# A change to a kernel

A Trainium2 kernel in raw Bass. Each change is traced through the code before it is run; then its result is given, and at the end why.

## The inputs

From the reference program:

~~~python
kernel_name = 'mk_seq_preln_d1_jaxref_r4_102af7'
~~~

The reference program's inputs, by name, type and shape:

~~~text
L0_attn_x: float32 [8, 512, 256]
L0_attn_qkv_w: float32 [768, 256]
L0_attn_out_w: float32 [256, 256]
L0_ffn_w1_w: float32 [1024, 256]
L0_ffn_w1_s: float32 [1024]
L0_ffn_w2_w: float32 [1024, 256]
L0_ffn_w2_s: float32 [1024]
L0_ffn_h1_w: float32 [1024, 1024]
L0_ffn_h1_s: float32 [1024]
L0_ffn_h2_w: float32 [1024, 1024]
L0_ffn_h2_s: float32 [1024]
L0_ffn_w3_w: float32 [256, 1024]
L0_ffn_w3_s: float32 [256]
~~~

## The kernel

This version passes the check below. Parts that the changes do not touch are left out, as marked.

~~~python
import concourse.bass as bass
from concourse import mybir
from contextlib import ExitStack
F32 = mybir.dt.float32
F32R = mybir.dt.float32r
U16 = mybir.dt.uint16
I32 = mybir.dt.int32
ALU = mybir.AluOpType
ACT = mybir.ActivationFunctionType
AX = mybir.AxisListType
P = 128
NB, SEQ, EMB = 8, 512, 256
HEADS, HD = 16, 16
HID = 1024
NT = SEQ // P
NF = EMB // P
NH = HID // P
HPT = P // HD
# ... lines 19 to 25 stand in the diff
LATER = UNITS - GROUPS
FAR = UNITS - 2 * GROUPS
KEYS = 2 * P
COLS = KEYS + NGLOB
# ... lines 30 to 40 stand in the diff
W_H2 = W_H1 + NH * HID
W_DN = W_H2 + NH * HID
W_COLS = W_DN + NH * EMB
# ... lines 44 to 51 stand in the diff
FFN_TILES = GATED + DEEP
HALVES = 2 * UNITS
B6_USES = 1 + 2 * NT
DOWN_BANKS = (3, 7, 4, 5)
B6_PROJECTED = (2, 4, 6, 8)
def tile_at(n, lag):
    i, rest = divmod(n - lag, GROUPS)
    return i if rest == 0 and 0 <= i < NT else None
# ... lines 60 to 66 stand in the diff
        def sem(name):
            return ctx.enter_context(nc.semaphore(name))
        base = (nc.sbuf_base + 31) // 32 * 32
        arena_bytes = (nc.sbuf_usable_end - base) // 32 * 32 - 64
        ctx.enter_context(nc.sbuf_tensor("arena", [P, arena_bytes // 4], F32))
        used = [base]
        def sb(name, shape, dt=F32, at=None):
            size = 4
            for n in shape[1:]:
                size *= n
            if at is None:
                at = used[0]
                used[0] = (at + size + 31) // 32 * 32
                assert used[0] <= base + arena_bytes, (name, used[0] - base, arena_bytes)
            return nc.alloc_sbuf_tensor_at(name, shape, dt, offset=at)
        W = sb("W", [P, W_COLS], F32R)
        a_at = used[0]
        a_hi = sb("a_hi", [P, NH, SEQ], F32R)
        a_lo = sb("a_lo", [P, NH, SEQ], F32R)
        b_at = used[0]
        b_hi = sb("b_hi", [P, NH, SEQ], F32R)
        b_lo = sb("b_lo", [P, NH, SEQ], F32R)
        scratch = [a_at]
        def in_a(name, shape):
            at = scratch[0]
# ... lines 92 to 96 left out
            return sb(name, shape, at=at)
        Sm = in_a("Sm", [P, SM_RING, UH, COLS])
        PT = in_a("PT", [P, 2, 2, UH, P])
        PgT = in_a("PgT", [UH * NGLOB, 2, P])
        junk = in_a("junk", [P, CHECK])
        Qs = sb("Qs", [P, PAIRS, SEQ], F32R, at=b_at)
        Ks = sb("Ks", [P, PAIRS, SEQ], F32R, at=b_at + PAIRS * SEQ * 4)
        split_at = used[0]
        x2_hi = sb("x2_hi", [P, NF, SEQ], F32R)
        x2_lo = sb("x2_lo", [P, NF, SEQ], F32R)
        split = sb("split", [P, 4, SEQ], F32R, at=split_at)
        x_in = sb("x_in", [P, NT, EMB])
        x_res = sb("x_res", [P, NT, EMB])
        featT = sb("featT", [P, NF, SEQ])
        q = sb("q", [P, NF, SEQ])
        k = sb("k", [P, NF, SEQ])
        v = sb("v", [P, NT, EMB])
        xn = sb("xn", [P, NT, EMB])
        rot = xn[:, :, :].rearrange("p (r t) e -> p r (t e)", r=2)
        silu = xn
        Vg = sb("Vg", [UH * NGLOB, EMB])
# ... lines 118 to 126 stand in the diff
        mv1 = sb("mv1", [P, NT, 2])
        ve1 = sb("ve1", [P, NT])
        rstd1 = sb("rstd1", [P, NT])
        bn2 = sb("bn2", [P, NT, 6])
        mv2 = sb("mv2", [P, NT, 2])
        ve2 = sb("ve2", [P, NT])
        rstd2 = sb("rstd2", [P, NT])
# ... lines 134 to 140 left out
        scales = sb("scales", [P, 4, NH])
        s3 = sb("s3", [P, EMB])
        cos_sin = sb("cos_sin", [P, 2, SEQ])
        msk = sb("msk", [P, 2, KEYS])
        consts = sb("consts", [P, small.shape[1]])
        at = 0
        ident = consts[:, at:at + P]
        at += P
        headmask = consts[:, at:at + HPT]
        at += HPT
        even_odd = consts[:, at:at + 2]
        at += 2
# ... lines 153 to 159 left out
        bank = [ctx.enter_context(nc.psum_tensor(f"bank{i}", [P, 512], F32)) for i in range(8)]
# ... lines 161 to 185 left out
        down_done = sem("down_done")
        down_scaled = sem("down_scaled")
        y_done = sem("y_done")
# ... lines 189 to 202 stand in the diff
        pg_done = sem("pg_done")
        cur_turned = sem("cur_turned")
        prev_turned = sem("prev_turned")
        glob_turned = sem("glob_turned")
        cur_kept = sem("cur_kept")
        prev_kept = sem("prev_kept")
        glob_kept = sem("glob_kept")
# ... lines 210 to 215 left out
        mv2_done = sem("mv2_done")
        ve2_done = sem("ve2_done")
        rstd2_done = sem("rstd2_done")
        xn2_done = sem("xn2_done")
# ... lines 220 to 228 left out
        def at_round(b, per, n):
            return b * per + n
# ... lines 231 to 233 left out
        def _(sp):
            def load_x(b):
                sp.dma_start(x_in[:, :, :], x_v[b]).then_inc(x_loaded, 16)
            def store_y(b):
                for t in range(NT):
                    sp.wait_ge(y_done, at_round(b, NT, t + 1))
                    sp.dma_start(out_v[b, t], x_res[:, t, :]).then_inc(y_stored, 16)
            def next_x(b):
                sp.wait_ge(x1_done, at_round(b, NT, NT))
                load_x(b + 1)
            def save_split(b, f):
# ... lines 245 to 264 stand in the diff
            sp.dma_start(cos_sin[:, :, :], rope).then_inc(attn_loaded, 16)
            sp.dma_start(msk[:, :, :], mask).then_inc(attn_loaded, 16)
            sp.dma_start(out_w[:, :, :], outT).then_inc(attn_loaded, 16)
            sp.dma_start(scales[:, :, :], ffn_s).then_inc(attn_loaded, 16)
            sp.dma_start(s3[:, :], s3row.broadcast_to([P, EMB])).then_inc(attn_loaded, 16)
            def save_weights(n):
                c0, c1 = W_PARTS[n]
                sp.dma_start(w_scratch[:, c0:c1], ffn_w[:, c0:c1]).then_inc(scratch_written[n], 16)
            save_weights(0)
# ... lines 274 to 281 stand in the diff
                sp.wait_ge(scratch_written[n], 16)
                sp.dma_start(W[:, c0:c1].bitcast(F32), w_scratch[:, c0:c1]).then_inc(w_loaded[n], 16)
            sp.wait_ge(low_found, 1)
# ... lines 285 to 300 stand in the diff
        @block.tensor
        def _(pe):
            def ln1_transposes(b):
                for t in range(NT):
                    pe.wait_ge(xn1_done, at_round(b, NT, t + 1))
                    for f in range(NF):
                        mm = nc.tensor.transpose(bank[4 + f][:, t * P:(t + 1) * P],
                                                 xn[:, t, f * P:(f + 1) * P], ident)
                        if t == NT - 1:
                            mm.then_inc(ln1_turned, 1)
            def qk_projection(b):
                pe.wait_ge(xnT_done, at_round(b, NF, NF))
                for n in range(2 * NF):
                    f, kind = n // 2, n % 2
                    col = kind * EMB + f * P
                    for kk in range(NF):
                        mm = nc.tensor.matmul(bank[[6, 7, 4, 5][n]][:, :], qkv_w[:, kk, col:col + P],
                                              featT[:, kk, :], start=(kk == 0), stop=(kk == NF - 1))
                    mm.then_inc(qk_done, 1)
            def v_projection(b):
                for t in range(NT):
                    pe.wait_ge(rot_done, at_round(b, 2 * NF, t + 1))
                    for kk in range(NF):
                        mm = nc.tensor.matmul(bank[[6, 7, 4, 5][t]][:, 0:EMB], featT[:, kk, t * P:(t + 1) * P],
# ... lines 325 to 329 left out
            def down_tile(b, t, number, general):
                for kk in range(NH):
                    for part, h in enumerate((a_hi, a_lo)):
# ... lines 333 to 336 left out
                        mm = nc.tensor.matmul(bank[number][:, 0:EMB], lhsT, rhs,
                                              start=(kk == 0 and part == 0), stop=(kk == NH - 1 and part == 1))
                mm.then_inc(down_done, 1)
            def out_projection(b, i):
                pe.wait_ge(b6_free, at_round(b, B6_USES, B6_PROJECTED[i] - 1))
                pe.wait_ge(pv_kept, at_round(b, NT, i + 1))
                for f in range(NF):
                    mm = nc.tensor.matmul(bank[6][:, 0:EMB], featT[:, f, i * P:(i + 1) * P], out_w[:, f, :],
                                          start=(f == 0), stop=(f == NF - 1))
                mm.then_inc(o_done, 1)
            def ln2_transposes(b, i):
                pe.wait_ge(b6_free, at_round(b, B6_USES, B6_PROJECTED[i]))
                pe.wait_ge(xn2_done, at_round(b, NT, i + 1))
                for f in range(NF):
                    mm = nc.tensor.transpose(bank[6][:, f * P:(f + 1) * P], xn[:, i, f * P:(f + 1) * P], ident)
                mm.then_inc(ln2_turned, 1)
            def attention(b, general=None):
                first = general is None
                def global_scores():
                    pe.wait_ge(kg_done, at_round(b, 1, 1))
                    pe.wait_ge(vg_kept, at_round(b, 1, 1))
                    for i in range(2):
                        for f in range(NF):
                            col = (i * NF + f) * HPT * NGLOB
                            mm = nc.tensor.matmul(bank[6][:, col:col + HPT * NGLOB],
                                                  q[:, f, (i + 2) * P:(i + 3) * P],
                                                  Kg[:, f, :, :].rearrange("p h j -> p (h j)"), start=True, stop=True)
# ... lines 364 to 372 stand in the diff
                        if hs >= 3:
                            pe.wait_ge(s_free, at_round(b, HALVES, hs - 2))
                        for c2 in range(2):
                            rows = slice(half * PARTS * HD, (half + 1) * PARTS * HD)
                            pair = g * UH // 2 + c2
                            mm = nc.tensor.matmul(bank[hs % 3][:, c2 * KEYS + lo:(c2 + 1) * KEYS],
                                                  Qs[rows, pair, i * P:(i + 1) * P],
                                                  Ks[rows, pair, i * P + lo - P:(i + 1) * P], start=True, stop=True)
                        mm.then_inc(s_done, 1)
                def transposes(n):
                    i = n // GROUPS
                    pe.wait_ge(norm_done, at_round(b, UNITS, n + 1))
                    if n:
                        pe.wait_ge(cur_kept, at_round(b, UNITS, n))
                    else:
                        pe.wait_ge(v_kept, at_round(b, NT, NT))
                        if not first:
                            pe.wait_ge(y_done, at_round(b, NT, 0))
                    for c in range(UH):
                        mm = nc.tensor.transpose(bank[5][:, c * P:(c + 1) * P], Sm[:, n % SM_RING, c, P:KEYS], ident)
# ... lines 393 to 395 left out
                    m = n - GROUPS
# ... lines 397 to 404 left out
                    if m:
                        pe.wait_ge(glob_kept, at_round(b, FAR, m))
                    pe.wait_ge(pg_done, at_round(b, FAR, m + 1))
                    nc.tensor.transpose(bank[3][0:UH * NGLOB, 0:P], Pg[:, n % SM_RING, :], ident)\
                        .then_inc(glob_turned, 1)
                def weighted_values(n):
                    i, g = n // GROUPS, n % GROUPS
                    f = g * UH // HPT
                    pe.wait_ge(cur_kept, at_round(b, UNITS, n + 1))
                    if i:
                        pe.wait_ge(prev_kept, at_round(b, LATER, n - GROUPS + 1))
                        if i > 1:
                            pe.wait_ge(glob_kept, at_round(b, FAR, n - 2 * GROUPS + 1))
# ... lines 418 to 449 left out
            def ffn_tile(out, w_at, width, m, h_hi, h_lo, tiles, general, wait=None):
                for kk in range(tiles):
# ... lines 452 to 456 left out
                    for part, h in enumerate((h_hi, h_lo)):
                        rhs = h[:, kk, :].bitcast(F32) if general else h[:, kk, :]
                        mm = nc.tensor.matmul(out, lhsT, rhs, start=(kk == 0 and part == 0),
                                              stop=(kk == tiles - 1 and part == 1))
                return mm
            def gated_tile(b, s, general):
                half, m = s // NH, s % NH
                if s == 0:
                    pe.wait_ge(s_free, at_round(b, HALVES, HALVES))
                    pe.wait_ge(glob_kept, at_round(b, FAR, FAR))
# ... lines 467 to 471 left out
                for u in range(2):
                    mm = ffn_tile(bank[s % 4][:, u * HALF:(u + 1) * HALF], W_UP + u * NF * HID, HID, m,
# ... lines 474 to 476 left out
            def ffn_hidden(b, general, last):
# ... lines 478 to 481 left out
                        between[s]()
                    gated_tile(b, s, general)
                for layer, (w_at, h_hi, h_lo) in enumerate(((W_H1, a_hi, a_lo), (W_H2, b_hi, b_lo))):
# ... lines 485 to 493 stand in the diff
                            def wait(kk, before=before):
                                if kk >= NH - 4:
                                    pe.wait_ge(ffn_free, at_round(b, FFN_TILES, before - NH + kk + 1))
                        ffn_tile(bank[m % 4][:, :], w_at, HID, m, h_hi, h_lo, NH, general, wait)\
                            .then_inc(deep_done, 1)
                if not last:
# ... lines 500 to 507 left out
            def rounds(general):
# ... lines 509 to 515 left out
                for t in range(NT):
                    down_tile(NB - 1, t, DOWN_BANKS[t], general)
# ... lines 518 to 522 left out
        def _(act):
            def keep_xnT(b):
                for f in range(NF):
                    act.wait_ge(ln1_turned, at_round(b, NF, f + 1))
                    nc.scalar.copy(featT[:, f, :], bank[4 + f][:, :]).then_inc(xnT_done, 1)
            def split_hi(b, n):
# ... lines 529 to 538 stand in the diff
                    nc.scalar.copy(v[:, t, :], bank[[6, 7, 4, 5][t]][:, 0:EMB]).then_inc(v_kept, 1)
            def keep_even_heads(b, i):
                act.wait_ge(pv_done, at_round(b, UNITS, GROUPS * (i + 1)))
                nc.scalar.activation(featT[:, :, i * P:(i + 1) * P],
                                     bank[7][:, :].rearrange("p (f s q) -> p f s q", f=NF, s=2)[:, :, 0, :],
                                     ACT.Copy, scale=even_odd[:, 0:1]).then_inc(pv_even_kept, 1)
# ... lines 545 to 561 stand in the diff
                    act.wait_ge(prev_turned, at_round(b, LATER, n - GROUPS + 1))
# ... lines 563 to 568 stand in the diff
                    if (i := tile_at(n, SPLIT_LAG)) is not None:
                        keep_x2hi(b, i)
                    if n < UNITS:
                        exponentials(n)
                    if GROUPS <= n - T_LAG < UNITS:
                        keep_prev(n - T_LAG)
                    if first and n >= STEPS - CHECKS:
                        check_weights(n - (STEPS - CHECKS))
            def check_weights(n):
                c1 = (n + 1) * CHECK
                part = [c1 <= end for _, end in W_PARTS].index(True)
                act.wait_ge(w_loaded[part], 16)
                if n:
                    act.wait_ge(low_summed, n)
                nc.scalar.activation(junk[:, :], W[:, c1 - CHECK:c1].bitcast(U16)[:, 0:2 * CHECK:2], ACT.Copy,
                                     accum_out=low_sum[:, n:n + 1]).then_inc(low_summed, 1)
            def ffn_hidden(b, last):
                def up_hi(s):
                    half, m = s // NH, s % NH
                    act.wait_ge(mul_done, at_round(b, GATED, s + 1))
                    nc.scalar.copy(a_hi[:, m, half * HALF:(half + 1) * HALF], bank[s % 4][:, HALF:SEQ])\
# ... lines 590 to 592 left out
                for s in range(GATED):
# ... lines 594 to 596 left out
                    nc.scalar.activation(silu[:, s % 2, :], bank[s % 4][:, 0:HALF], ACT.Silu,
                                         scale=scales[:, 0, s % NH:s % NH + 1]).then_inc(silu_done, 1)
# ... lines 599 to 601 left out
                        keep_x2hi(b, NT - 1)
                up_hi(GATED - 1)
                for n in range(DEEP):
                    layer, m = n // NH, n % NH
# ... lines 606 to 618 stand in the diff
            keep_xnT(0)
            for n in range(2 * NF):
                split_hi(0, n)
            keep_v(0)
# ... lines 623 to 630 left out
        def _(dve):
            def ln1_stats(b, t):
                if t == 0:
                    dve.wait_ge(x_loaded, at_round(b, 16, 16))
                nc.vector.bn_stats(bn1[:, t, :], x_in[:, t, :]).then_inc(bn1_done, 1)
                dve.wait_ge(bn1_done, at_round(b, NT, t + 1))
                dve.nop(nofuse=True)
                nc.vector.bn_aggr(mv1[:, t, :], bn1[:, t, :]).then_inc(mv1_done, 1)
            def ln1_apply(b, t):
                dve.wait_ge(rstd1_done, at_round(b, NT, t + 1))
                nc.vector.tensor_scalar(xn[:, t, :], x_in[:, t, :], mv1[:, t, 0:1], rstd1[:, t:t + 1],
                                        ALU.subtract, ALU.mult).then_inc(xn1_done, 1)
            def rope(b, n):
                src = bank[[6, 7, 4, 5][n]]
                dst = (q, k)[n % 2][:, n // 2, :]
                dve.wait_ge(qk_done, at_round(b, 2 * NF, n + 1))
                if n >= 2:
                    dve.wait_ge(rope_done, at_round(b, 2 * NF, n - 1))
                nc.vector.tensor_tensor(dst, src[:, :], cos_sin[:, 0, :], ALU.mult).then_inc(cos_done, 1)
                nc.vector.stream_shuffle(rot[:, n % 2, :], src[:, :], [p ^ 1 for p in range(32)])\
                    .then_inc(rot_done, 1)
# ... lines 652 to 659 stand in the diff
                    Vg[:, :].rearrange("p (f c d) -> p f c d", f=NF, c=UH),
                    bank[6][0:UH * NGLOB, 0:EMB].rearrange("p (f c d) -> p f c d", f=NF, c=UH),
                    vg_mask.unsqueeze(1).unsqueeze(3).broadcast_to([UH * NGLOB, NF, UH, P // UH]), ALU.mult)\
                    .then_inc(vg_kept, 1)
            def global_keys(b):
                dve.wait_ge(rope_done, at_round(b, 2 * NF, 2 * NF))
                nc.vector.tensor_tensor(
                    Kg[:, :, :, :], k[:, :, 0:NGLOB].unsqueeze(2).broadcast_to([P, NF, HPT, NGLOB]),
                    headmask.unsqueeze(1).unsqueeze(3).broadcast_to([P, NF, HPT, NGLOB]), ALU.mult).then_inc(kg_done, 1)
            def finish_y(b, t, number):
                ps = bank[number][:, 0:EMB]
                dve.wait_ge(down_done, at_round(b, NT, t + 1))
                nc.vector.tensor_tensor(ps, ps, s3[:, :], ALU.mult).then_inc(down_scaled, 1)
                dve.wait_ge(down_scaled, at_round(b, NT, t + 1))
                nc.vector.tensor_tensor(x_res[:, t, :], x_res[:, t, :], ps, ALU.add).then_inc(y_done, 1)
            def keep_odd_heads(b, i):
                dve.wait_ge(pv_even_kept, at_round(b, NT, i + 1))
                dst = featT[:, :, i * P:(i + 1) * P]
                nc.vector.scalar_tensor_tensor(
                    dst, bank[7][:, :].rearrange("p (f s q) -> p f s q", f=NF, s=2)[:, :, 1, :],
                    even_odd[:, 1:2], dst, ALU.mult, ALU.add).then_inc(pv_kept, 1)
            def residual(b, i):
# ... lines 682 to 684 left out
                nc.vector.tensor_tensor(x_res[:, i, :], x_in[:, i, :], bank[6][:, 0:EMB], ALU.add)\
                    .then_inc(b6_free, 1)
                dve.wait_ge(b6_free, at_round(b, B6_USES, B6_PROJECTED[i]))
                nc.vector.bn_stats(bn2[:, i, :], x_res[:, i, :]).then_inc(x1_done, 1)
# ... lines 689 to 698 stand in the diff
                    x2_lo[:, :, i * P:(i + 1) * P], bank[6][:, 0:EMB].rearrange("p (f q) -> p f q", f=NF),
                    x2_hi[:, :, i * P:(i + 1) * P].bitcast(F32), ALU.subtract).then_inc(b6_free, 1)
            def attention(b, first):
                def global_scores():
                    dve.wait_ge(g_done, at_round(b, 1, 1))
# ... lines 704 to 713 stand in the diff
                    if n >= SM_RING:
                        m = n - SM_RING
                        if m < GROUPS:
                            dve.wait_ge(cur_turned, at_round(b, UNITS, m + 1))
                        else:
                            dve.wait_ge(prev_turned, at_round(b, LATER, m - GROUPS + 1))
                    if n == 2 * GROUPS:
                        dve.wait_ge(gs_done, at_round(b, 1, 1))
                    if i > 1:
                        nc.vector.tensor_copy(buf[:, :, KEYS:COLS], Gs[:, i - 2, g * UH:(g + 1) * UH, :])
                    for half in range(2):
                        hs = 2 * n + half
                        dve.wait_ge(s_done, at_round(b, HALVES, hs + 1))
                        dve.nop(nofuse=True)
                        for c2 in range(2):
                            c = 2 * c2 + half
                            h = g * UH + c
# ... lines 731 to 741 stand in the diff
                    nc.vector.reciprocal(rinv[:, r, :], rowsum[:, r, :]).then_inc(rinv_done, 1)
                def keep_cur(n):
                    dve.wait_ge(cur_turned, at_round(b, UNITS, n + 1))
                    if n >= 2:
# ... lines 746 to 760 stand in the diff
                        inverse_sums(n - 1)
                    if 0 <= n - T_LAG < UNITS:
# ... lines 763 to 769 stand in the diff
                    low_bits()
            def low_bits():
                dve.wait_ge(low_summed, CHECKS)
                nc.vector.tensor_reduce(low_all[:, :], low_sum[:, :], AX.X, ALU.max).then_inc(low_found, 1)
                dve.wait_ge(low_moved, 16)
                nc.vector.tensor_reduce(low_max[:, :], low_row[:, :], AX.X, ALU.max).then_inc(low_found, 1)
                dve.wait_ge(low_found, 2)
                nc.vector.tensor_scalar(low_int[:, :], low_max[:, :], 0.0, None, ALU.is_gt).then_inc(low_ready, 1)
            def ffn_hidden(b, last):
                def up_lo(s):
                    half, m = s // NH, s % NH
                    cols = slice(half * HALF, (half + 1) * HALF)
                    dve.wait_ge(uphi_done, at_round(b, GATED, s + 1))
                    nc.vector.tensor_tensor(a_lo[:, m, cols], bank[s % 4][:, HALF:SEQ],
                                            a_hi[:, m, cols].bitcast(F32), ALU.subtract).then_inc(ffn_free, 1)
                keep_odd_heads(b, NT - 1)
                keep_x2lo(b, NT - 2)
                for s in range(GATED):
                    up = bank[s % 4][:, HALF:SEQ]
                    dve.wait_ge(silu_done, at_round(b, GATED, s + 1))
                    nc.vector.scalar_tensor_tensor(up, up, scales[:, 1, s % NH:s % NH + 1], silu[:, s % 2, :],
# ... lines 791 to 797 stand in the diff
                for n in range(DEEP):
                    layer, m = n // NH, n % NH
                    h_hi, h_lo = ((b_hi, b_lo), (a_hi, a_lo))[layer]
                    dve.wait_ge(gelu_done, at_round(b, DEEP, n + 1))
# ... lines 802 to 815 stand in the diff
            for t in range(NT):
                ln1_stats(0, t)
            for t in range(NT):
                ln1_apply(0, t)
            dve.wait_ge(attn_loaded, 16 * N_CONST)
            for n in range(2 * NF):
                rope(0, n)
            for n in range(2 * NF):
                split_lo(0, n)
# ... lines 825 to 833 left out
            for t in range(NT):
                finish_y(NB - 1, t, DOWN_BANKS[t])
        @block.gpsimd
        def _(pool):
            def rsqrt(b, t, mv, ve, rstd, stats, ve_done, done):
                pool.wait_ge(stats, at_round(b, NT, t + 1))
                pool.nop(nofuse=True)
                nc.gpsimd.tensor_scalar(ve[:, t:t + 1], mv[:, t, 1:2], LN_EPS, None, ALU.add).then_inc(ve_done, 1)
                pool.wait_ge(ve_done, at_round(b, NT, t + 1))
                nc.gpsimd.tensor_tensor(rstd[:, t:t + 1], ve[:, t:t + 1], minus_half, ALU.pow).then_inc(done, 1)
            def ln1(b):
                for t in range(NT):
                    rsqrt(b, t, mv1, ve1, rstd1, mv1_done, ve1_done, rstd1_done)
            def rope(b):
                for n in range(2 * NF):
                    dst = (q, k)[n % 2][:, n // 2, :]
                    pool.wait_ge(rot_done, at_round(b, 2 * NF, n + 1))
                    nc.gpsimd.tensor_tensor(rot[:, n % 2, :], rot[:, n % 2, :], cos_sin[:, 1, :], ALU.mult)\
                        .then_inc(sin_done, 1)
# ... lines 853 to 858 stand in the diff
                    c0, c1 = (0 if i else P), KEYS
                    pool.wait_ge(rinv_done, at_round(b, UNITS, n + 1))
                    if i > 1:
                        nc.gpsimd.tensor_tensor(
                            Pg[:, n % SM_RING, :].rearrange("p (c j) -> p c j", j=NGLOB),
                            Sm[:, n % SM_RING, :, KEYS:COLS],
                            rinv[:, r, :].unsqueeze(2).broadcast_to([P, UH, NGLOB]), ALU.mult).then_inc(pg_done, 1)
                    rows = Sm[:, n % SM_RING, :, c0:c1]
# ... lines 867 to 875 stand in the diff
            attention(0)
            with pool.Fori(1, NB) as b:
                ln1(b)
                rope(b)
                attention(b)
def rope_tables(np):
    inv_freq = (np.float32(1.0) / np.float32(10000.0)
                ** (np.arange(0, HD, 2, dtype=np.float32) / np.float32(HD))).astype(np.float32)
    freqs = np.outer(np.arange(SEQ, dtype=np.float32), inv_freq).astype(np.float32)
    emb = np.concatenate([freqs, freqs], -1)
    sign = np.where(np.arange(HD) % 2 == 0, -1.0, 1.0).astype(np.float32)
    cos = np.tile(np.cos(emb).T, (HPT, 1))
    sin = np.tile((np.sin(emb) * sign).T, (HPT, 1))
# ... lines 889 to 899 stand in the diff
    pick[:NGLOB] = np.tile(np.eye(NGLOB, dtype=np.float32), (1, UH))
    vg = np.zeros((P, UH), np.float32)
    vg[:UH * NGLOB] = np.arange(UH * NGLOB)[:, None] // NGLOB == np.arange(UH)[None, :]
    small = np.concatenate([np.eye(P, dtype=np.float32), headmask, even_odd,
                            minus_half, pick, vg], 1).astype(np.float32)
    return np.ascontiguousarray(window), np.ascontiguousarray(small)
def kernel(**inputs):
    import numpy as np
    import concourse.bacc as bacc
    from concourse.bass_utils import run_bass_kernel_spmd
    given = {n: np.asarray(a) for n, a in inputs.items()}
    def tiled(a):
        return np.ascontiguousarray(a.reshape(-1, P, a.shape[-1]).transpose(1, 0, 2))
    heads = np.arange(HEADS).reshape(NF, 2, UH).transpose(0, 2, 1).reshape(-1)
    order = (heads[:, None] * HD + np.arange(HD)[None, :]).reshape(-1)
    qkv = given["L0_attn_qkv_w"]
    qkv = np.concatenate([qkv[:2 * EMB], qkv[2 * EMB:][order]], 0)
    ffn_w = np.concatenate([tiled(given[f"L0_ffn_{n}_w"].T).reshape(P, -1) for n in ("w1", "w2", "h1", "h2", "w3")], 1)
    ffn_s = np.stack([given[f"L0_ffn_{n}_s"].reshape(NH, P).T for n in ("w1", "w2", "h1", "h2")], 1)
    window, small = masks(np)
    arrays = {
        "x": given["L0_attn_x"], "qkvT": tiled(qkv.T), "outT": tiled(given["L0_attn_out_w"].T[order]),
        "ffn_w": ffn_w, "ffn_s": ffn_s, "s3row": given["L0_ffn_w3_s"].reshape(1, EMB),
        "rope": rope_tables(np), "mask": window, "small": small,
# ... lines 924 to 933 left out
~~~

## The check

Each version is built for the chip and then run in the instruction-level simulator with its race detector on. The run must end, and the outputs must be finite and agree with the reference within bounds. A version can fail by a data race, a semaphore race, a deadlock, NaN or inf, wrong values, a read of memory that it has not written, or a refusal by the build. The simulator fills memory that was never written with NaN and refuses most reads of bytes that still belong to an earlier tile.

## Change 1, to the kernel above

~~~diff
--- before.py
+++ after.py
@@ -19,7 +19,7 @@
 NGLOB = 4
 SCALE = HD ** -0.5
 LN_EPS = 1e-5
-NEG = -3.0e38
+FAR_OFF = 3.0e38
 UH = 4
 UNITS = NT * HEADS // UH
 GROUPS = HEADS // UH
@@ -30,11 +30,13 @@
 SM_RING = 3
 PARTS = 4
 PAIRS = HEADS // 2
+SPLIT_SCALE = (-SCALE, 1.0)
 Q_PARTS, K_PARTS = (0, 0, 1, 1), (2, 3, 2, 3)
-STACK_LOADS = 2 * 2 * PARTS
+SAVES = 2 * PARTS
+LOADS = 2 * NF
 STAT_RING = 4
 T_LAG, PV_LAG = 2, 3
-HEADS_LAG, O_LAG, RES_LAG, APPLY_LAG, TURN_LAG, SPLIT_LAG = 7, 8, 9, 10, 11, 12
+HEADS_LAG, O_LAG, RES_LAG, TURN_LAG, SPLIT_LAG = 7, 8, 9, 11, 12
 STEPS = UNITS + PV_LAG
 G_STEP = 2 * GROUPS - 2
 W_UP, W_H1 = 0, 2 * NF * HID
@@ -44,8 +46,8 @@
 W_PARTS = [(W_UP, W_H1), (W_H1, W_H2), (W_H2, W_DN), (W_DN, W_COLS)]
 CHECK = 2048
 CHECKS = W_COLS // CHECK
-LN1_TILE, QK_TILE = 0, 1
-SPLIT_TILES = (3, 4, 6, 7)
+STATS_TILE, APPLY_TILE, LN1_TILE, QK_TILE = 0, 1, 5, 6
+SPLIT_TILES = (8, 9, 12, 13)
 HALF = SEQ // 2
 GATED = 2 * NH
 DEEP = 2 * NH
@@ -60,7 +62,8 @@
 def layer_kernel(nc, x, qkvT, outT, ffn_w, ffn_s, s3row, rope, mask, small, out):
     x_v = x.rearrange("b (t p) e -> b p t e", p=P)
     out_v = out.rearrange("b (t p) e -> b t p e", p=P)
-    qk_scratch = [nc.dram_tensor(f"qk_scratch{f}", (P, 4, SEQ), F32, kind="Internal").ap() for f in range(NF)]
+    qk_scratch = [nc.dram_tensor(f"qk_scratch{f}", (2, PAIRS // NF, P, SEQ), F32, kind="Internal").ap()
+                  for f in range(NF)]
     w_scratch = nc.dram_tensor("w_scratch", (P, W_COLS), F32, kind="Internal").ap()
     ctx = ExitStack()
     with ctx:
@@ -118,9 +121,8 @@
         Kg = sb("Kg", [P, NF, HPT, NGLOB])
         Pg = sb("Pg", [P, SM_RING, UH * NGLOB])
         Gs = sb("Gs", [P, 2, HEADS, NGLOB])
-        gmax = sb("gmax", [P, 2, HEADS])
-        mx = sb("mx", [P, STAT_RING, UH])
-        negm = sb("negm", [P, STAT_RING, UH])
+        gmin = sb("gmin", [P, 2, HEADS])
+        smin = sb("smin", [P, STAT_RING, UH])
         rowsum = sb("rowsum", [P, STAT_RING, UH])
         rinv = sb("rinv", [P, STAT_RING, UH])
         bn1 = sb("bn1", [P, NT, 6])
@@ -189,14 +191,13 @@
         qkhi_done = sem("qkhi_done")
         split_done = sem("split_done")
         split_saved = [sem(f"split_saved{f}") for f in range(NF)]
-        stacked = [sem(f"stacked{f}") for f in range(NF)]
+        stacked = [sem(f"stacked{t}") for t in range(NT)]
         kg_done = sem("kg_done")
         g_done = sem("g_done")
         gs_done = sem("gs_done")
         b6_free = sem("b6_free")
         s_done = sem("s_done")
         s_free = sem("s_free")
-        negm_done = sem("negm_done")
         exp_done = sem("exp_done")
         rinv_done = sem("rinv_done")
         norm_done = sem("norm_done")
@@ -245,20 +246,29 @@
                 sp.wait_ge(split_done, at_round(b, 2 * NF, 2 * f + 2))
                 sp.nop(nofuse=True)
                 if not (isinstance(b, int) and b == 0):
-                    sp.wait_ge(stacked[f], at_round(b, 16 * STACK_LOADS, 0))
-                sp.dma_start(qk_scratch[f], split[:, :, :].bitcast(F32)).then_inc(split_saved[f], 16)
-            def load_stacks(b, f):
-                sp.wait_ge(split_saved[f], at_round(b, 16, 16))
-                sp.nop(nofuse=True)
+                    for t in range(NT):
+                        sp.wait_ge(stacked[t], at_round(b, 16 * LOADS, 0))
+                        sp.nop(nofuse=True)
+                for kind, order in enumerate((Q_PARTS, K_PARTS)):
+                    rows = qk_scratch[f][kind].rearrange("s (e a d) c -> a s e d c", e=2, a=PARTS)
+                    for part in range(PARTS):
+                        sp.dma_start(rows[part].rearrange("s e d c -> (s e) d c"),
+                                     split[:, order[part], :].bitcast(F32)).then_inc(split_saved[f], 16)
+            def load_stacks(b):
+                for f in range(NF):
+                    sp.wait_ge(split_saved[f], at_round(b, 16 * SAVES, 16 * SAVES))
+                    sp.nop(nofuse=True)
                 if not (isinstance(b, int) and b == 0):
                     sp.wait_ge(deep_done, at_round(b, DEEP, 0))
-                rows = qk_scratch[f].rearrange("(s e d) r c -> e r d s c", e=2, d=HD)
-                for dst, order in ((Qs, Q_PARTS), (Ks, K_PARTS)):
-                    for e in range(2):
-                        for part in range(PARTS):
-                            p0 = (e * PARTS + part) * HD
-                            sp.dma_start(dst[p0:p0 + HD, f * PAIRS // NF:(f + 1) * PAIRS // NF, :].bitcast(F32),
-                                         rows[e, order[part]]).then_inc(stacked[f], 16)
+                    sp.nop(nofuse=True)
+                for t in range(NT):
+                    cols = slice(t * P, (t + 1) * P)
+                    for f in range(NF):
+                        pairs = slice(f * PAIRS // NF, (f + 1) * PAIRS // NF)
+                        for kind, dst in enumerate((Qs, Ks)):
+                            sp.dma_start(dst[:, pairs, cols].bitcast(F32),
+                                         qk_scratch[f][kind].rearrange("s p c -> p s c")[:, :, cols])\
+                                .then_inc(stacked[t], 16)
             load_x(0)
             sp.dma_start(consts[:, :], small).then_inc(attn_loaded, 16)
             sp.dma_start(qkv_w[:, :, :], qkvT).then_inc(attn_loaded, 16)
@@ -274,8 +284,7 @@
             save_weights(1)
             for f in range(NF):
                 save_split(0, f)
-            for f in range(NF):
-                load_stacks(0, f)
+            load_stacks(0)
             save_weights(2)
             save_weights(3)
             for n, (c0, c1) in enumerate(W_PARTS):
@@ -285,16 +294,17 @@
             sp.dma_start(low_row[0:1, :].rearrange("a (p o) -> a p o", o=1), low_all[:, :])\
                 .then_inc(low_moved, 16)
             def one_round(b):
-                load_stacks(b, 0)
-                save_split(b, 1)
-                load_stacks(b, 1)
+                load_stacks(b)
                 store_y(b - 1)
+            def prepare(b):
+                for f in range(NF):
+                    save_split(b, f)
             next_x(0)
-            save_split(1, 0)
+            prepare(1)
             with sp.Fori(1, NB - 1) as b:
                 one_round(b)
                 next_x(b)
-                save_split(b + 1, 0)
+                prepare(b + 1)
             one_round(NB - 1)
             store_y(NB - 1)
             sp.wait_ge(y_stored, 16 * NT * NB)
@@ -364,9 +374,8 @@
                     mm.then_inc(g_done, 1)
                 def scores(n):
                     i, g = n // GROUPS, n % GROUPS
-                    if i == 0 and g % 2 == 0:
-                        f = g * UH // HPT
-                        pe.wait_ge(stacked[f], at_round(b, 16 * STACK_LOADS, 16 * STACK_LOADS))
+                    if g == 0:
+                        pe.wait_ge(stacked[i], at_round(b, 16 * LOADS, 16 * LOADS))
                     lo = 0 if i else P
                     for half in range(2):
                         hs = 2 * n + half
@@ -485,9 +494,10 @@
                     for m in range(NH):
                         before = GATED + NH * layer
                         pe.wait_ge(ffn_free, at_round(b, FFN_TILES, before + m - 3))
-                        if layer == 1 and m == LN1_TILE and not last:
+                        n = layer * NH + m
+                        if n == LN1_TILE and not last:
                             ln1_transposes(b + 1)
-                        if layer == 1 and m == QK_TILE and not last:
+                        if n == QK_TILE and not last:
                             qk_projection(b + 1)
                         wait = None
                         if m == 0:
@@ -529,10 +539,11 @@
                 f, kind = n // 2, n % 2
                 act.wait_ge(rope_done, at_round(b, 2 * NF, n + 1))
                 if f:
-                    act.wait_ge(split_saved[0], at_round(b, 16, 16))
+                    act.wait_ge(split_saved[0], at_round(b, 16 * SAVES, 16 * SAVES))
                 elif not (isinstance(b, int) and b == 0):
-                    act.wait_ge(split_saved[1], at_round(b, 16, 0))
-                nc.scalar.copy(split[:, 2 * kind, :], (q, k)[kind][:, f, :]).then_inc(qkhi_done, 1)
+                    act.wait_ge(split_saved[1], at_round(b, 16 * SAVES, 0))
+                nc.scalar.activation(split[:, 2 * kind, :], (q, k)[kind][:, f, :], ACT.Copy,
+                                     scale=SPLIT_SCALE[kind]).then_inc(qkhi_done, 1)
             def keep_v(b):
                 for t in range(NT):
                     act.wait_ge(v_done, at_round(b, NT, t + 1))
@@ -545,17 +556,17 @@
             def keep_x2hi(b, i):
                 act.wait_ge(ln2_turned, at_round(b, NT, i + 1))
                 if i == 0:
-                    act.wait_ge(split_saved[1], at_round(b, 16, 16))
+                    act.wait_ge(split_saved[1], at_round(b, 16 * SAVES, 16 * SAVES))
                 nc.scalar.copy(x2_hi[:, :, i * P:(i + 1) * P],
                                bank[6][:, 0:EMB].rearrange("p (f q) -> p f q", f=NF)).then_inc(x2hi_done, 1)
             def attention(b, first):
                 def exponentials(n):
                     i, r = n // GROUPS, n % STAT_RING
                     c0, c1 = (0 if i else P), (COLS if i > 1 else KEYS)
-                    act.wait_ge(negm_done, at_round(b, UNITS, n + 1))
+                    act.wait_ge(s_free, at_round(b, HALVES, 2 * n + 2))
                     for c in range(UH):
                         row = Sm[:, n % SM_RING, c, c0:c1]
-                        ex = nc.scalar.activation(row, row, ACT.Exp, bias=negm[:, r, c:c + 1], scale=SCALE,
+                        ex = nc.scalar.activation(row, row, ACT.Exp, bias=smin[:, r, c:c + 1], scale=-1.0,
                                                   accum_out=rowsum[:, r, c:c + 1])
                     ex.then_inc(exp_done, 1)
                 def keep_prev(n):
@@ -563,6 +574,9 @@
                     act.wait_ge(pv_done, at_round(b, UNITS, n - 1))
                     nc.scalar.copy(PT[:, n % 2, 0, :, :].rearrange("p c q -> p (c q)"), bank[4][:, :])\
                         .then_inc(prev_kept, 1)
+                    if n >= 2 * GROUPS:
+                        act.wait_ge(glob_turned, at_round(b, FAR, n - 2 * GROUPS + 1))
+                        nc.scalar.copy(PgT[:, n % 2, :], bank[3][0:UH * NGLOB, 0:P]).then_inc(glob_kept, 1)
                 for n in range(STEPS):
                     if (i := tile_at(n, HEADS_LAG)) is not None:
                         keep_even_heads(b, i)
@@ -606,13 +620,13 @@
                     h_hi = (b_hi, a_hi)[layer]
                     ps = bank[m % 4][:, :]
                     s = scales[:, 2 + layer, m:m + 1]
-                    if n == NH + LN1_TILE and not last:
+                    if n == LN1_TILE and not last:
                         keep_xnT(b + 1)
                     act.wait_ge(deep_done, at_round(b, DEEP, n + 1))
                     nc.scalar.activation(h_hi[:, m, :], ps, ACT.Gelu, scale=s)
                     nc.scalar.activation(ps, ps, ACT.Gelu, scale=s).then_inc(gelu_done, 1)
-                    if layer == 1 and m in SPLIT_TILES and not last:
-                        split_hi(b + 1, SPLIT_TILES.index(m))
+                    if n in SPLIT_TILES and not last:
+                        split_hi(b + 1, SPLIT_TILES.index(n))
                 if not last:
                     keep_v(b + 1)
             act.wait_ge(attn_loaded, 16 * N_CONST)
@@ -652,8 +666,9 @@
             def split_lo(b, n):
                 f, kind = n // 2, n % 2
                 dve.wait_ge(qkhi_done, at_round(b, 2 * NF, n + 1))
-                nc.vector.tensor_tensor(split[:, 2 * kind + 1, :], (q, k)[kind][:, f, :],
-                                        split[:, 2 * kind, :].bitcast(F32), ALU.subtract).then_inc(split_done, 1)
+                nc.vector.scalar_tensor_tensor(split[:, 2 * kind + 1, :], (q, k)[kind][:, f, :], SPLIT_SCALE[kind],
+                                               split[:, 2 * kind, :].bitcast(F32), ALU.mult, ALU.subtract)\
+                    .then_inc(split_done, 1)
             def keep_vg(b):
                 dve.wait_ge(vg_done, at_round(b, 1, 1))
                 nc.vector.tensor_tensor(
@@ -689,10 +704,6 @@
                 dve.wait_ge(x1_done, at_round(b, NT, i + 1))
                 dve.nop(nofuse=True)
                 nc.vector.bn_aggr(mv2[:, i, :], bn2[:, i, :]).then_inc(mv2_done, 1)
-            def ln2_apply(b, i):
-                dve.wait_ge(rstd2_done, at_round(b, NT, i + 1))
-                nc.vector.tensor_scalar(xn[:, i, :], x_res[:, i, :], mv2[:, i, 0:1], rstd2[:, i:i + 1],
-                                        ALU.subtract, ALU.mult).then_inc(xn2_done, 1)
             def keep_x2lo(b, i):
                 dve.wait_ge(x2hi_done, at_round(b, NT, i + 1))
                 nc.vector.tensor_tensor(
@@ -704,10 +715,10 @@
                     nc.vector.tensor_copy(Gs[:, :, :, :].rearrange("p i h j -> p (i h j)"),
                                           bank[6][:, 0:2 * HEADS * NGLOB]).then_inc(b6_free, 1)
                     dve.wait_ge(b6_free, at_round(b, B6_USES, 1))
-                    nc.vector.tensor_reduce(gmax[:, :, :].rearrange("p i h -> p (i h)"),
+                    nc.vector.tensor_reduce(gmin[:, :, :].rearrange("p i h -> p (i h)"),
                                             Gs[:, :, :, :].rearrange("p i h j -> p (i h) j"),
-                                            AX.X, ALU.max).then_inc(gs_done, 1)
-                def masked_max(n):
+                                            AX.X, ALU.min).then_inc(gs_done, 1)
+                def masked_min(n):
                     i, g, r = n // GROUPS, n % GROUPS, n % STAT_RING
                     lo = 0 if i else P
                     buf = Sm[:, n % SM_RING, :, :]
@@ -731,11 +742,9 @@
                             tt = nc.vector.tensor_tensor_reduce(
                                 out=buf[:, c, lo:KEYS], in0=bank[hs % 3][:, c2 * KEYS + lo:(c2 + 1) * KEYS],
                                 in1=msk[:, int(i == 1), lo:KEYS], scale=1.0,
-                                scalar=gmax[:, i - 2, h:h + 1] if i > 1 else NEG,
-                                op0=ALU.add, op1=ALU.max, accum_out=mx[:, r, c:c + 1])
+                                scalar=gmin[:, i - 2, h:h + 1] if i > 1 else FAR_OFF,
+                                op0=ALU.add, op1=ALU.min, accum_out=smin[:, r, c:c + 1])
                         tt.then_inc(s_free, 1)
-                    dve.wait_ge(s_free, at_round(b, HALVES, 2 * n + 2))
-                    nc.vector.tensor_scalar(negm[:, r, :], mx[:, r, :], -SCALE, None, ALU.mult).then_inc(negm_done, 1)
                 def inverse_sums(n):
                     r = n % STAT_RING
                     dve.wait_ge(exp_done, at_round(b, UNITS, n + 1))
@@ -746,15 +755,9 @@
                         dve.wait_ge(pv_done, at_round(b, UNITS, n - 1))
                     nc.vector.tensor_copy(PT[:, n % 2, 1, :, :].rearrange("p c q -> p (c q)"), bank[5][:, :])\
                         .then_inc(cur_kept, 1)
-                    if n >= 2 * GROUPS:
-                        dve.wait_ge(glob_turned, at_round(b, FAR, n - 2 * GROUPS + 1))
-                        nc.vector.tensor_copy(PgT[:, n % 2, :], bank[3][0:UH * NGLOB, 0:P]).then_inc(glob_kept, 1)
-                if not first:
-                    for t in range(NT):
-                        finish_y(b - 1, t, DOWN_BANKS[t])
                 for n in range(STEPS):
                     if n < UNITS:
-                        masked_max(n)
+                        masked_min(n)
                     if (i := tile_at(n, HEADS_LAG)) is not None:
                         keep_odd_heads(b, i)
                     if 0 <= n - 1 < UNITS:
@@ -763,7 +766,7 @@
                         keep_cur(n - T_LAG)
                     if n == G_STEP + 1:
                         global_scores()
-                    for lag, stage in ((SPLIT_LAG, keep_x2lo), (RES_LAG, residual), (APPLY_LAG, ln2_apply)):
+                    for lag, stage in ((SPLIT_LAG, keep_x2lo), (RES_LAG, residual)):
                         if (i := tile_at(n, lag)) is not None:
                             stage(b, i)
                 if first:
@@ -791,7 +794,7 @@
                                                    ALU.mult, ALU.mult).then_inc(mul_done, 1)
                     if s:
                         up_lo(s - 1)
-                    for at, stage in ((1, residual), (3, ln2_apply), (5, keep_x2lo)):
+                    for at, stage in ((1, residual), (5, keep_x2lo)):
                         if s == at:
                             stage(b, NT - 1)
                 up_lo(GATED - 1)
@@ -802,14 +805,14 @@
                     nc.vector.tensor_tensor(h_lo[:, m, :], bank[m % 4][:, :], h_hi[:, m, :].bitcast(F32),
                                             ALU.subtract).then_inc(ffn_free, 1)
                     if not last:
-                        if n < NT:
-                            ln1_stats(b + 1, n)
-                        if 3 <= n < 3 + NT:
-                            ln1_apply(b + 1, n - 3)
-                        if n >= NH + QK_TILE and n - NH - QK_TILE < 2 * NF:
-                            rope(b + 1, n - NH - QK_TILE)
-                        if layer == 1 and m in SPLIT_TILES:
-                            split_lo(b + 1, SPLIT_TILES.index(m))
+                        if STATS_TILE <= n < STATS_TILE + NT:
+                            ln1_stats(b + 1, n - STATS_TILE)
+                        if APPLY_TILE <= n < APPLY_TILE + NT:
+                            ln1_apply(b + 1, n - APPLY_TILE)
+                        if QK_TILE <= n < QK_TILE + 2 * NF:
+                            rope(b + 1, n - QK_TILE)
+                        if n in SPLIT_TILES:
+                            split_lo(b + 1, SPLIT_TILES.index(n))
                 if not last:
                     keep_vg(b + 1)
                     global_keys(b + 1)
@@ -853,6 +856,12 @@
                     pool.wait_ge(sin_done, at_round(b, 2 * NF, n + 1))
                     pool.wait_ge(cos_done, at_round(b, 2 * NF, n + 1))
                     nc.gpsimd.tensor_tensor(dst, dst, rot[:, n % 2, :], ALU.add).then_inc(rope_done, 1)
+            def ln2(b, t):
+                rsqrt(b, t, mv2, ve2, rstd2, mv2_done, ve2_done, rstd2_done)
+                pool.wait_ge(rstd2_done, at_round(b, NT, t + 1))
+                pool.nop(nofuse=True)
+                nc.gpsimd.tensor_scalar(xn[:, t, :], x_res[:, t, :], mv2[:, t, 0:1], rstd2[:, t:t + 1],
+                                        ALU.subtract, ALU.mult).then_inc(xn2_done, 1)
             def attention(b):
                 for n in range(UNITS):
                     i, r = n // GROUPS, n % STAT_RING
@@ -867,9 +876,9 @@
                     nc.gpsimd.tensor_tensor(rows, rows, rinv[:, r, :].unsqueeze(2).broadcast_to([P, UH, c1 - c0]),
                                             ALU.mult).then_inc(norm_done, 1)
                     if (t := tile_at(n, RES_LAG - 1)) is not None:
-                        rsqrt(b, t, mv2, ve2, rstd2, mv2_done, ve2_done, rstd2_done)
+                        ln2(b, t)
                 for t in (NT - 2, NT - 1):
-                    rsqrt(b, t, mv2, ve2, rstd2, mv2_done, ve2_done, rstd2_done)
+                    ln2(b, t)
             pool.wait_ge(attn_loaded, 16 * N_CONST)
             ln1(0)
             rope(0)
@@ -889,11 +898,11 @@
     return np.ascontiguousarray(np.stack([cos, sin], 1).astype(np.float32))
 def masks(np):
     qi, kj = np.arange(P)[:, None], np.arange(P)[None, :]
-    before, own = np.where(kj >= qi, 0.0, NEG), np.where(kj <= qi, 0.0, NEG)
-    before_1 = np.where((kj >= qi) | (kj < NGLOB), 0.0, NEG)
+    before, own = np.where(kj >= qi, 0.0, FAR_OFF), np.where(kj <= qi, 0.0, FAR_OFF)
+    before_1 = np.where((kj >= qi) | (kj < NGLOB), 0.0, FAR_OFF)
     window = np.stack([np.concatenate([before, own], 1), np.concatenate([before_1, own], 1)], 1).astype(np.float32)
     rows = np.arange(P)
-    headmask = (rows[:, None] // HD == np.arange(HPT)[None, :]).astype(np.float32)
+    headmask = np.where(rows[:, None] // HD == np.arange(HPT)[None, :], -SCALE, 0.0).astype(np.float32)
     even_odd = np.stack([(rows // HD) % 2 == 0, (rows // HD) % 2 == 1], 1).astype(np.float32)
     minus_half = np.full((P, 1), -0.5, np.float32)
     pick = np.zeros((P, UH * NGLOB), np.float32)
~~~

### Trace

1. The diff, hunk by hunk.
 - Constants: `NEG` becomes `FAR_OFF`; `SPLIT_SCALE`, `SAVES` = 8, `LOADS` = 4; `APPLY_LAG` goes; tiles renumbered (`STATS_TILE` 0, `APPLY_TILE` 1, `LN1_TILE` 5, `QK_TILE` 6, `SPLIT_TILES` 8, 9, 12, 13).
 - DRAM: `qk_scratch` becomes (2, 4, 128, 512) per f.
 - SBUF: `gmin`, `smin` replace `gmax`, `mx`, `negm`.
 - Semaphores: `stacked` per t (4); `negm_done` goes.
 - SP: `save_split` is 8 DMAs, `load_stacks` 16 DMAs per round; new order `one_round`, `prepare`.
 - PE: `scores` waits `stacked[i]`; ln1 transposes and the qk projection move to deep tiles 5 and 6.
 - ACT: scaled split, `exponentials` on `smin`, `keep_prev` copies `PgT` from bank 3.
 - DVE: scaled `split_lo`, `masked_min`, `ln2_apply` gone, the `PgT` copy gone, the `finish_y` loop in `attention` gone, stage tables shortened, tile numbers moved.
 - Pool: `ln2` also writes `xn`.
 - Host: masks positive, `headmask` holds -SCALE.

2. Scores arithmetic. Qs now holds -0.25·q, so bank values are -0.25·qk. The mask adds 3e38, the minimum is taken, and `activation(..., bias=smin, scale=-1.0)` gives exp(smin - s), the usual stable softmax. Kg takes -SCALE through `headmask`, so the global scores have the same sign, and `gmin` reduces with min. A masked entry gives exp of about -3e38, which is 0. In `split_lo`, q·SPLIT_SCALE - hi matches the ACT rounding source. The values are consistent.

3. `exponentials(n)` waits `s_free` at 2n+2. Is `smin` complete then? Both halves end in `tt.then_inc(s_free, 1)`, and the Trainium skill calls the VectorE queue strict FIFO; the earlier c2 = 0 result carries no increment of its own. The removed `negm` read used that same count before its own read. Ring reuse: `masked_min(4)` overwrites slot 0. DVE has by then passed `inverse_sums(2)` in step 3, which waits `exp_done` >= 3 in round 0, so exponential 0 has read its bias.

4. Scratch counts. `save_split` raises `split_saved[f]` 8 times by 16, which is 128 = 16·SAVES per round; every waiter uses that full count. `load_stacks` raises `stacked[t]` by 2·2·16 = 64 = 16·LOADS; `scores` at g = 0 waits 64 in round 0. Intermediate values are never waited for. Rewriting the scratch waits all four `stacked[t]` at b·64.

5. Scratch addresses. Partition p of the split is (s, e, d), 4·2·16 = 128. The view places part a at row e·64 + a·16 + d of pair s. Merging (s e): the e step is 64·512 and the s step 128·512 = 2·64·512, so the merge is legal. `Qs[:, pairs, cols]` loads row p of pair s, the layout that the old p0 = (e·4+part)·16 produced. The DMA pairs an [8, 16, 512] view with [128, 512], equal element counts; the Trainium skill does not say whether the shapes must be equal, so a small doubt stays.

6. Moved tiles. In the deep loop of round 0, DVE applies ln1 at n = 1..4, and PE reads at n = 5 after `xn1_done` 4; DVE's step 4 needs only deep tile 4, already issued. ACT runs `keep_xnT` before waiting for deep tile 5, and PE's `qk_projection` at n = 6 waits `xnT_done`. `rope` writes `rot` over xn only after `qk_done`, hence after the transposes. The split overlays x2_hi; ACT writes it after `deep_done` 9, past every gated matmul. Split 2 at n = 12 waits `split_saved[0]`, whose `split_done` 2 comes at DVE n = 9. No cycle there.

7. `PgT` on ACT: `keep_prev(n)` waits `pv_done` >= n-1, so the use of slot n%2 by unit n-2 is finished, and `glob_turned` orders the bank 3 read after the transpose. PE waits `glob_kept` before turning into bank 3 again. This is ordered.

8. Pool `ln2`: at n = 9 it waits `mv2_done` 1, raised by DVE's `residual` in step 10. DVE's step 10 needs exponentials to 9 and norms to 8, all earlier than Pool's `ln2(b, 0)`. Operands are SBUF, so legal for GpSimd. `ln2_transposes` waits `xn2_done`.

9. The removed `finish_y` loop. Who now raises `y_done` for rounds 0 to 6? The only `then_inc(y_done, 1)` is inside `finish_y`. The deleted lines were `if not first: for t in range(NT): finish_y(b - 1, t, DOWN_BANKS[t])`. No hunk adds a call. The sole printed call left is `finish_y(NB - 1, t, DOWN_BANKS[t])` at the very end of DVE's program.
 Could the omitted DVE lines 825 to 833 hold one? They are unchanged, and in the passing version the deleted loop already covered b-1 for every later round; a second call would scale the bank by s3 again and add it to x_res twice. The hunk offsets (old 746 to new 755, old 763 to new 766) also leave no room for an unseen addition.

10. Waiters on `y_done`, round 1. PE, in `transposes(0)` with `first` false: `pe.wait_ge(y_done, at_round(b, NT, 0))`, which is 1·4 + 0 = 4. The semaphore stands at 0. SP, in `one_round(1)`: `store_y(0)` waits `y_done` >= 1, also at 0.
 DVE in round 1: `masked_min(0)`, `masked_min(1)`, `inverse_sums(0)`, `masked_min(2)`, `inverse_sums(1)`, then `keep_cur(0)`, which waits `cur_turned` >= 1·16 + 1 = 17. That increment follows PE's `transposes(0)`, stuck on `y_done`. DVE's queue is in order, so its final `finish_y` is never reached. If some earlier DVE wait stops it instead, the result is the same: PE's count of 4 cannot come.

11. Does anything fail earlier? Round 0 skips that wait through `if not first`, and steps 2 to 8 found no race or unwritten read in it. `smin` and `gmin` are written by `masked_min` and `global_scores` before their readers.

12. Weighing: the lost producer of `y_done` is certain on every schedule and is met at the start of round 1. The DMA shape question in step 5 is the only thing that could come before it. Forecast: the kernel should stop with PE waiting for `y_done` 4, SP for `y_done` 1 and DVE for `cur_turned` 17.

Verdict before the run: it deadlocks (chance of passing: 3 in 100).

### Result

The version deadlocked.

~~~text
DeadlockException: Deadlock detected!
simulate(): machine quiescent with 23 timeline(s) still parked — deadlock:
  core 0 I-4171: parked on SemWait { wait: SyncWait { sync_type: semaphore, id: 133, ant_name: Some("y_done"), wait_mode: sem_ge_reg, wait_value: None, wait_reg: Some("PE_tmp_4079") }, receive_overhead_ns: 29 }
  core 0 I-6674: parked on SemWait { wait: SyncWait { sync_type: semaphore, id: 147, ant_name: Some("s_free"), wait_mode: sem_ge_reg, wait_value: None, wait_reg: Some("Activation_tmp_6671") }, receive_overhead_ns: 8 }
[cut]
~~~

## Trying a fix

Steps 9 and 10 found it. The first printed line, I-4171, is PE parked on `y_done`; I-6674 is ACT on `s_free`, downstream; the rest is cut. The repair must supply `finish_y(b - 1, ...)` once per later round, before `keep_cur(0)`; the old place does so.

~~~diff
--- before.py
+++ after.py
@@ -756,4 +756,7 @@
                     nc.vector.tensor_copy(PT[:, n % 2, 1, :, :].rearrange("p c q -> p (c q)"), bank[5][:, :])\
                         .then_inc(cur_kept, 1)
+                if not first:
+                    for t in range(NT):
+                        finish_y(b - 1, t, DOWN_BANKS[t])
                 for n in range(STEPS):
                     if n < UNITS:
~~~

Rounds 1 to 7 raise `y_done` by 4 for the round before, and the final loop serves round 7, so PE's count of 4b and `store_y` are met. `finish_y` waits only `down_done`, which needs nothing from the new round, so no cycle appears. The risk is a fault that the stop hid: the reordered `load_stacks`, scratch reuse or the omitted waits in later rounds. The counts at the printed places agree, so passing is likely. Chance of passing: 88 in 100.

The patched version passed the check.

The pass confirms that the restored loop gives `y_done` its increments in the later rounds; the patched version was not run on a chip. The patch cures the fault and takes back only the deletion, so the rest of the change stays. The forecast's "`finish_y` waits only `down_done`" is false: it also waits for `down_scaled`, which its own multiply raises, so that wait makes no cycle. That `down_done` "needs nothing from the new round" is false too: in PE's left-out lines, where the down tiles of the rounds before the last are issued, each tile after the first waits for the new round's `v_kept`; ACT raises it in `keep_v(b + 1)` at the end of the round before, so that wait makes no cycle.

## Why change 1 failed

The rule that decides the case comes from the code: a `wait_ge` needs increments that can still arrive, and none may stand behind a wait that depends on it. Before the change, DVE ran the `finish_y` loop ahead of `for n in range(STEPS):`, so they came before it needed any transpose. The debugging page of the Trainium skill lists an unsatisfiable semaphore wait as a cause of hangs, so a chip would hang too (not run).

The trace in hindsight. The verdict was right, and the message shows the PE wait; the forecast SP and DVE waits are in no printed line. Steps 9 and 10 decided it and hold. Step 8 is false in its numbers: "at n = 9 it waits `mv2_done` 1, raised by DVE's `residual` in step 10". With `RES_LAG` 9, `tile_at(n, RES_LAG - 1)` gives n = 8 for tile 0, and `residual` runs in step 9. That step needs exponentials to 8 and `keep_cur(7)`, so norms to 7, not "exponentials to 9 and norms to 8". The conclusion of no cycle there stands.

Step 6 is also false in two counts, which it gives as if they started at 0: the deep loop of round 0 prepares round 1, so PE waits for `xn1_done` up to 4 + 4 = 8, and `save_split(1, 0)` needs `split_done` 4 + 2 = 6; its order stands. The shape doubt of step 5 is settled: the build accepted the DMAs, and the patched version, with the same DMAs, passed. The hunk offsets that step 9 quotes (old 746 and 763) do not reach the left-out lines 825 to 833; the hunks on both sides of those lines do: old 802 to new 805 and old 853 to new 856 are both shifted by 3, and the first is as long after the change as before, so no line was added between them. The conclusion of step 9 stands.

To carry over. When a change deletes a block, list each semaphore the deleted lines raised and find, for every wait on it, the remaining increments that can still arrive while that wait holds its engine, round by round.
